# A change to a kernel

A Trainium2 kernel in raw Bass. Each change is traced through the code before it is run; then its result is given, and at the end why.

## The inputs

From the reference program:

~~~python
kernel_name = 'mk_flamingo_gated_d1_seqx_r4_2a2c68'
~~~

The reference program's inputs, by name, type and shape:

~~~text
x: float32 [4, 1024, 256]
ctx_1024: float32 [4, 77, 256]
g_xattn: float32 [1]
g_ffn: float32 [1]
L0_xattn_W_q: float32 [256, 256]
L0_xattn_b_q: float32 [256]
L0_xattn_W_k: float32 [256, 256]
L0_xattn_b_k: float32 [256]
L0_xattn_W_v: float32 [256, 256]
L0_xattn_b_v: float32 [256]
L0_xattn_W_o: float32 [256, 256]
L0_xattn_b_o: float32 [256]
L0_ffn_ln_g: float32 [256]
L0_ffn_ln_b: float32 [256]
L0_ffn_Wr: float32 [256, 7]
L0_ffn_W1: float32 [7, 256, 1024]
L0_ffn_W3: float32 [7, 256, 1024]
L0_ffn_W2: float32 [7, 1024, 256]
L0_ffn_W1s: float32 [256, 1024]
L0_ffn_W3s: float32 [256, 1024]
L0_ffn_W2s: float32 [1024, 256]
~~~

## The kernel

This version passes the check below. Parts that the changes do not touch are left out, as marked.

~~~python
from contextlib import ExitStack
import concourse.bass as bass
import concourse.mybir as mybir
F32 = mybir.dt.float32
F32R = mybir.dt.float32r
I32 = mybir.dt.int32
U32 = mybir.dt.uint32
ALU = mybir.AluOpType
ACT = mybir.ActivationFunctionType
AX = mybir.AxisListType
P = 128
B, S, D = 4, 1024, 256
SK = 77
H, DH = 16, 16
FF = 1024
E = 7
CAP = 732
EPS = 1e-5
T = B * S
N = 512
TT = N // P
NB = T // N
KD = D // P
NF = FF // P
NPAIR = H // 2
NG = H // 4
RT = 122
NR = CAP // RT
HALF = CAP // 2
NTT = T // P
NSL = E * NR
WCOLS = KD * FF
PIECE = 512
NPIECE = 3 * WCOLS // PIECE
RING = 4
# ... lines 36 to 42 stand in the diff
TABLE_AT = 4
NSTEP0 = WCOLS // PIECE
MAX_HEADS = ((0, 6), (6, 12), (12, 16))
class Turn:
    def __init__(self, i, c):
        self.i, self.c = i, c
        self.n = i * 2 + c
    def at(self, n):
        return isinstance(self.n, int) and self.n == n
    def next(self):
        return Turn(self.i, 1) if self.c == 0 else Turn(self.i + 1, 0)
    def prev(self):
        return Turn(self.i, 0) if self.c == 1 else Turn(self.i - 1, 1)
def first_period(do, b):
    n = b.next()
    do("project_keys")
    do("norm", b)
# ... lines 60 to 90 stand in the diff
        do(step, n, *args)
    def up(k):
        do("up", f, k)
# ... lines 94 to 101 stand in the diff
    up(2)
    do("project", b)
    nxt("queries")
    nxt("stack")
    do("norm2", b)
    down(0)
    down(1)
    nxt("maxima", 0)
    up(3)
    do("transpose_z", b)
    up(4)
    down(2)
    do("logits", b)
    up(5)
    do("logits_T", b)
    down(3)
    nxt("maxima", 1)
    up(6)
    nxt("maxima", 2)
    down(4)
    down(5)
    nxt("maxima", 3)
    up(7)
    nxt("maxima_T")
    nxt("stack_maxima")
    down(6)
    do("last_hidden", f)
    nxt("first_scores")
    if not b.at(NB - 2):
        do("norm", n.next())
    down(7)
    do("shared_out", f)
def last_period(do, b):
    f = b.prev()
    def up(n, e=f):
# ... lines 137 to 143 stand in the diff
    up(2)
    do("project", b)
    do("norm2", b)
    down(0)
    down(1)
# ... lines 149 to 153 left out
    do("logits", b)
    down(3)
    up(6)
    do("logits_T", b)
# ... lines 158 to 179 left out
    down(NF - 1, b)
    do("shared_out", b)
def token_blocks(eng, steps):
    def do(step, *args):
        if step in steps:
# ... lines 185 to 194 stand in the diff
    with eng.Fori(0, E // 2) as i:
        expert(Turn(i, 0))
        expert(Turn(i, 1))
    expert(Turn(E // 2, 0))
def val_at(par, j):
    return DH * j + 64 * par
def den_at(par, j):
    return DH * j + 64 * (1 - par)
# ... lines 203 to 208 stand in the diff
    def did(self, ins):
        self.k += 1
        ins.then_inc(self.sem, 1)
    def wait(self):
        self.eng.wait_ge(self.sem, self.base + self.k)
def build(nc, a, out):
# ... lines 215 to 230 left out
    W0 = ar(0, 2, 3, WCOLS)
# ... lines 232 to 235 left out
    qst = ar(80, NPAIR, N)
    kst = ar(96, NPAIR, 2, SK)
    kbd = ar(101, KD, 8, SK)
    hTs = [ar(130, 2, KD, N), ar(106, 2, KD, N)]
    gT = ar(114, 2, RING, N)
    ctx_s = ar(114, 2, KD, B * SK)
    k_s = ar(119, 2, KD, B * SK)
    xe = [ar(130, 2, KD, CAP), ar(96, 2, KD, CAP)]
    wrs = sb("router_split", [P, KD, 2 * E], F32R)
    mtr = sb("row_max_T", [H, N], F32R)
    AF = sb("float_data", [P, 48 * KB], F32)
# ... lines 247 to 260 left out
    zb = af(36, TT, D)
    att = zb.rearrange("p a b -> p (a b)").rearrange("p (k n) -> p k n", k=KD)
# ... lines 263 to 269 left out
    hf = rc
    watt_stage = af(8, 4, 2 * D)
    sh_stage = [af(32, WCOLS // 2), af(40, WCOLS // 2), gf.rearrange("p a n -> p (a n)")]
    ctx_f = af(36, KD, B, SK)
    ident = sb("ident", [P, P])
# ... lines 275 to 277 left out
    lgs = sb("logits_T", [2 * E, N])
# ... lines 279 to 282 left out
    lng = sb("ln_gain", [P, KD])
    lnb = sb("ln_bias", [P, KD])
# ... lines 285 to 295 left out
    mx = sb("row_max", [P, TT, H])
# ... lines 297 to 302 left out
    bank = [ctx.enter_context(nc.psum_tensor(f"bank{j}", [P, 512], F32)) for j in range(8)]
    kscr = nc.dram_tensor("k_scratch", (2, D, B * SK), F32).ap()
    zscr = nc.dram_tensor("z_scratch", (T, D), F32).ap()
    at = {}
# ... lines 307 to 311 left out
        at[region_kb] = off + n
# ... lines 313 to 332 left out
    scores_ready exp_done pv_done recip_done attn_done ah_ready al_ready oproj_ready x1_ready mv2_ready rstd2_pre rstd2_ready
    z_ready z_stored zT_ready hh_ready hf_ready hl_ready lg_ready lgs_ready lgT_ready lg_done
# ... lines 335 to 338 left out
    sig = {n: sem(n) for n in names}
# ... lines 340 to 357 left out
        before = 32 if buf == 0 else 0
        return buf, (e.i * 3 + order.index((e.c, m)) + 1) * 16 + before
    def q_of(b):
        return hTs[0] if b.at(0) else qT
    def apart(eng):
        eng.sem_inc(sig["passed"], 1)
    block = ctx.enter_context(nc.Block())
    @block.sync
    def _(sp):
# ... lines 367 to 378 left out
        def project_keys():
            sp.wait_ge(sig["k_lo"], KD)
            for j in range(2):
                sp.dma_start(kscr[j].rearrange("(k p) t -> p k t", p=P), k_s[:, j].bitcast(F32)).then_inc(sig["k_stored"], 16)
        def load_shared(h):
            if h >= 3:
                sp.wait_ge(sig["wsplit_lo"], NSTEP0 + 2 * (h - 2))
            m, part = h // 2, h % 2
            kk = wsv[m].shape[1] // 2
            sp.dma_start(sh_stage[h % 3].rearrange("p (k f) -> p k f", k=kk), wsv[m][:, part * kk:(part + 1) * kk])\
# ... lines 389 to 396 stand in the diff
            if b.c == 0:
                bt = b.i
                sp.wait_ge(sig["zeros_ready"], 1)
                sp.wait_ge(sig["m_done"], b.n * TT)
                kd = kscr.rearrange("s (g j d) (b t) -> s j d g b t", g=KD, j=8, b=B)
                for j in range(8):
                    src = k_s[16 * j:16 * j + 16, 0, :, 0:SK].bitcast(F32) if b.at(0) else kd[0, j, :, :, bt, :]
                    sp.dma_start(kbd[16 * j:16 * j + 16, :, j, :].bitcast(F32), src).then_inc(sig["kbd_loaded"], 16)
                sp.wait_ge(sig["k_stored"], 32)
                sp.wait_ge(sig["scores_ready"], b.n * NPAIR)
# ... lines 407 to 411 left out
        def stack_queries(b):
            sp.wait_ge(sig["qh_ready"], (b.n + 1) * KD)
            if b.at(1):
                sp.wait_ge(sig["scores_ready"], NPAIR)
            for r in range(4):
                for base in (0, 64):
                    sp.dma_start(qst[base:base + 32, r::4, :].bitcast(F32), q_of(b)[32 * r:32 * r + 32, 0].bitcast(F32)).then_inc(sig["qst_loaded"], 16)
            sp.wait_ge(sig["ql_ready"], (b.n + 1) * KD)
            for r in range(4):
                sp.dma_start(qst[32:64, r::4, :].bitcast(F32), q_of(b)[32 * r:32 * r + 32, 1].bitcast(F32)).then_inc(sig["qst_loaded"], 16)
        def stack_maxima(b):
            sp.wait_ge(sig["mtr_ready"], b.n + 1)
            for r0, r1, loaded in ((0, 2, sig["qst_loaded"]), (2, NPAIR, sig["qst_rest_loaded"])):
                sp.dma_start(qst[96:112, r0:r1, :].bitcast(F32),
                             mtr[:, :].bitcast(F32).unsqueeze(1).broadcast_to([H, r1 - r0, N])).then_inc(loaded, 16)
        def store_z(b):
            sp.wait_ge(sig["z_ready"], (b.n + 1) * TT)
            sp.dma_start(z_rows[b.n], zb).then_inc(sig["z_stored"], 16)
            if not (b.at(NB - 2) or b.at(NB - 1)):
                sp.dma_start(xb[b.c], x_rows[b.n + 2]).then_inc(x_loaded[b.c], 16)
        def store_out(b):
            if b.at(NB - 1):
# ... lines 434 to 436 left out
        def load_weights(e):
            for j in range(3):
                sp.wait_ge(sig["wsplit_lo"], (e.n * 3 + 3 + j) * NSTEP0)
# ... lines 440 to 442 left out
        def expert(e):
            if not e.at(E - 1):
                load_weights(e.next())
        def first_weights(b):
            store_z(b)
            if b.at(NB - 1):
                load_weights(Turn(0, 0))
        token_blocks(sp, {"project_keys": project_keys, "keys": load_keys, "stack": stack_queries,
                          "stack_maxima": stack_maxima, "norm2": first_weights, "scores": load_more_shared,
                          "shared_out": store_out})
        with_experts(sp, expert)
        for c in range(2):
            sp.wait_ge(out_stored[c], 16 * NB // 2 + 16 * c)
        sp.wait_ge(sig["scattered"], 16 * NR * E)
    @block.gpsimd
    def _(pool):
        st = Steps(pool, sig["pool_const"], 0)
        def do(ins):
            st.did(ins)
            st.wait()
        pool.sem_inc(sig["ye_free"], 1)
        do(pool.memset(ident[:, :], 0.0))
        pool.affine_select(out=ident[:, :], in_=ident[:, :], compare_op=ALU.not_equal, fill=1.0, base=0,
# ... lines 466 to 469 left out
        do(pool.affine_select(out=kneg, in_=kneg.bitcast(F32), compare_op=ALU.not_equal, fill=-1.0, base=0,
                              pattern=[[-1, H], [0, SK]], channel_multiplier=1))
# ... lines 472 to 474 left out
        do(pool.affine_select(out=lower[:, :], in_=mones[:, :], compare_op=ALU.is_gt, fill=0.0, base=0,
                              pattern=[[1, P]], channel_multiplier=-1))
        do(pool.memset(vst[0:SK], 0.0))
        for par in range(2):
            for j in range(4):
                do(pool.memset(vst[0:SK, :, par, j, den_at(par, j):den_at(par, j) + DH], 1.0))
        pool.memset(passed[:, :], 0.0).then_inc(sig["ones_ready"], 1)
        def norm(b):
            pool.wait_ge(sig["rstd_ready"], b.n)
            pool.wait_ge(sig["mv_ready"], b.n + 1)
            apart(pool)
            pool.tensor_scalar(vs[0][:, :], mv[0][:, :, 1], EPS, None, ALU.add).then_inc(sig["rstd_pre"], 1)
            pool.wait_ge(sig["rstd_pre"], b.n + 1)
            pool.tensor_tensor(rstd[0][:, :], vs[0][:, :], nhalf[:, :], ALU.pow).then_inc(sig["rstd_ready"], 1)
            pool.wait_ge(sig["xn_ready"], (b.n + 1) * TT)
# ... lines 490 to 496 stand in the diff
                pool.tensor_tensor(aT[:, 1, k], att[:, k], aT[:, 0, k].bitcast(F32), ALU.subtract)\
                    .then_inc(sig["al_ready"], 1)
        def stationary_values(b):
            if b.c == 0:
                if b.at(0):
                    pool.wait_ge(sig["v_ready"], B)
                pool.wait_ge(sig["pv_done"], b.n * NPAIR)
                for par in range(2):
                    for j in range(4):
                        src = vall[0:SK, b.i, :].rearrange("t (g w j d) -> t g w j d", g=2, w=2, j=4)[:, :, par, j, :]
                        pool.tensor_copy(vst[0:SK, :, par, j, val_at(par, j):val_at(par, j) + DH], src)\
                            .then_inc(sig["vst_ready"], 1)
                        pool.wait_ge(sig["vst_ready"], b.i * 8 + par * 4 + j + 1)
        def norm2(b):
# ... lines 511 to 513 left out
            pool.tensor_scalar(vs[1][:, :], mv[1][:, :, 1], 1.0 + EPS, EPS * EPS, ALU.mult, ALU.add)\
# ... lines 515 to 517 left out
        def route_const(ch):
            if ch > 0:
                return
            pool.wait_ge(sig["lg_done"], NB)
            pool.wait_ge(sig["z_stored"], 16 * NB)
            pool.iota(r_em8, pattern=[[0, NTT], [1, E]], base=-8, channel_multiplier=0,
# ... lines 524 to 531 left out
            for n in range(NPIECE):
                m, j = n // 4, n % 4
                cols = slice(j * PIECE, (j + 1) * PIECE)
                pool.wait_ge(sig["wsplit_hi"], 4 * NSTEP0 + n + 1)
                pool.tensor_tensor(W1_[:, 1, m, cols], stage[matrix(Turn(0, 0), m)[0]][:, cols],
                                   W1_[:, 0, m, cols].bitcast(F32), ALU.subtract).then_inc(sig["wsplit_lo"], 1)
        def onehot_values():
# ... lines 539 to 541 left out
            for n in range(0, 2 * NTT, OHV):
                v = r_val[n // OHV % 2]
                pool.wait_ge(sig["oh_column"], n // OHV + 1)
                pool.tensor_tensor(v[:, :, 0], v[:, :, 1], wide(r_tok[:, n % NTT:n % NTT + OHV]), ALU.mult)\
                    .then_inc(sig["oh_val"], 1)
                pool.wait_ge(sig["oh_val"], n // OHV * 2 + 1)
                pool.tensor_tensor(v[:, :, 1], v[:, :, 1], wide(gall[:, n:n + OHV]), ALU.mult).then_inc(sig["oh_val"], 1)
# ... lines 549 to 559 left out
        for c in range(2):
            pool.wait_ge(out_stored[c], 16 * NB // 2 + 16 * c)
        def expert(e):
# ... lines 563 to 565 left out
            for half in range(2):
                pool.wait_ge(sig["acc_done"], T // P + (e.n * 2 + half + 1) * (NR // 2))
                apart(pool)
                for t in range(half * NR // 2, (half + 1) * NR // 2):
                    pool.indirect_dma_start(out2, bass.IndirectOffsetOnAxis(ap=sidx[e.c][0:RT, t:t + 1].bitcast(U32), axis=0),
                                            ye[0:RT, t, :], None, bounds_check=T - 1, oob_is_err=False,
                                            compute_op=ALU.add).then_inc(sig["scattered"], 16)
# ... lines 573 to 576 left out
    def _(act):
# ... lines 578 to 584 left out
        const(lng[:, :], a["L0_ffn_ln_g"].rearrange("(k p) -> p k", p=P), small=True)
        const(lnb[:, :], a["L0_ffn_ln_b"].rearrange("(k p) -> p k", p=P), small=True)
        const(wrf[:, :, :], a["L0_ffn_Wr"].rearrange("(k p) e -> p k e", p=P))
        const(bvb[:, :], a["L0_xattn_b_v"].partition_broadcast(SK))
# ... lines 589 to 592 left out
        def split_attention(j):
            act.copy(wat[:, 0, j], watt_stage[:, j]).then_inc(sig["wsplit_hi"], 1)
        def project_keys():
            act.wait_ge(sig["ctx_loaded"], 16 * KD)
            act.copy(ctx_s[:, 0], ctx_f.rearrange("p k b t -> p k (b t)")).then_inc(sig["ctx_hi"], 1)
# ... lines 598 to 604 left out
            for k in range(KD):
                act.wait_ge(sig["kps_ready"], k + 1)
                act.activation(k_s[:, 0, k], bank[k][:, 0:B * SK], ACT.Identity, bias=bk[:, k:k + 1])\
                   .then_inc(sig["k_hi"], 1)
        def project_values():
# ... lines 610 to 612 left out
            act.copy(wrs[:, :, 0:E], wrf[:, :, :]).then_inc(sig["wr_hi"], 1)
        def split_shared(h):
            act.wait_ge(shared_loaded[h % 3], 16 * (h // 3 + 1))
            for j in range(2):
                m, col = h // 2, (h % 2 * 2 + j) * PIECE
                act.copy(W0[:, 0, m, col:col + PIECE], sh_stage[h % 3][:, j * PIECE:(j + 1) * PIECE])\
                   .then_inc(sig["wsplit_hi"], 1)
        def transpose_x(b):
            for k in range(KD):
                act.wait_ge(sig["xT_ready"], b.n * KD + k + 1)
                act.copy(xT[:, 0, k], bank[6 + k][:, :]).then_inc(sig["xh_ready"], 1)
        def queries(b):
            for k in range(KD):
                act.wait_ge(sig["q_ready"], b.n * KD + k + 1)
                act.activation(q_of(b)[:, 0, k], bank[4 + k][:, :], ACT.Identity, bias=bq[:, k:k + 1])\
                   .then_inc(sig["qh_ready"], 1)
        def maxima_T(b):
            act.wait_ge(sig["mT_ready"], b.n + 1)
# ... lines 631 to 637 stand in the diff
                act.wait_ge(sig["pv_done"], b.n * NPAIR + p - 1)
            for w in range(2):
                last = act.activation(prob[p % 2][0:SK, w], bank[2 * (p % 2) + w][0:SK, :], ACT.Exp, scale=DH ** -0.5)
            last.then_inc(sig["exp_done"], 1)
# ... lines 642 to 652 stand in the diff
            act.wait_ge(sig["attn_done"], (b.n + 1) * NG)
            act.copy(q_of(b)[:, 0, 1], att[:, 1]).then_inc(sig["ah_ready"], 1)
# ... lines 655 to 665 stand in the diff
        def up(b, f):
            act.wait_ge(sig["a_ready"], b.n * NF + f + 1)
            if f >= 2:
                act.wait_ge(sig["gmul_done"], b.n * NF + f - 1)
# ... lines 670 to 674 left out
        def split_piece(e, n):
# ... lines 676 to 679 left out
            dst = (W1_ if e.c == 0 else W0)[:, 0, m, j * PIECE:(j + 1) * PIECE]
            act.copy(dst, stage[buf][:, j * PIECE:(j + 1) * PIECE]).then_inc(sig["wsplit_hi"], 1)
        def xe_hi(e, g):
            k, half = g % KD, g // KD
            ps = bank[XE_BANK[g] if e.at(0) else 7]
            act.wait_ge(sig["xeT_ready"], e.n * 4 + g + 1)
            act.activation(xe[e.c][:, 0, k, half * HALF:(half + 1) * HALF], ps[:, 0:HALF], ACT.Identity,
                           bias=lnb[:, k:k + 1], scale=lng[:, k:k + 1]).then_inc(sig["xe_hi"], 1)
        def first_pieces(k):
            for n in range(3 * k, 3 * k + 3):
                split_piece(Turn(0, 0), n)
# ... lines 691 to 699 left out
        def store_last(b):
            if b.at(NB - 1):
                act.wait_ge(sig["acc_done"], NB * TT)
                act.dma_start(out_rows[b.n], x1[b.c]).then_inc(out_stored[b.c], 16)
        def first_tokens():
            for g in range(4):
                xe_hi(Turn(0, 0), g)
        token_blocks(act, {"project_keys": project_keys, "project_values": project_values,
                           "first_scores": first_scores, "scores": scores, "attention_hi": attention_hi,
                           "transpose_x": transpose_x, "queries": queries, "maxima_T": maxima_T,
                           "transpose_z": transpose_z, "logits": logits, "up": up, "last_hidden": last_hidden,
                           "choose": choose, "count": count, "place": place,
                           "first_tokens": first_tokens, "shared_out": store_last})
        def expert(e):
            base = NB * NF + e.n * 2 * NF
            for n in range(2 * NF + 1):
# ... lines 716 to 721 left out
                if n >= 1:
                    act.wait_ge(sig["gmul_done"], base + n)
                    act.copy(gT[:, 0, (n - 1) % RING, 0:HALF], gf[:, (n - 1) % 2, 0:HALF]).then_inc(sig["gh_ready"], 1)
                if not e.at(E - 1) and n < NPIECE:
                    split_piece(e.next(), n)
                if not e.at(E - 1) and n in XT_AT:
                    xe_hi(e.next(), XT_AT.index(n))
        with_experts(act, expert)
    @block.vector
    def _(dve):
        def split_attention(n, j):
            dve.wait_ge(sig["wsplit_hi"], n + 1)
            dve.tensor_tensor(wat[:, 1, j], watt_stage[:, j], wat[:, 0, j].bitcast(F32), ALU.subtract)\
               .then_inc(sig["wsplit_lo"], 1)
        def project_keys():
            dve.wait_ge(sig["ctx_hi"], 1)
            dve.tensor_tensor(ctx_s[:, 1], ctx_f.rearrange("p k b t -> p k (b t)"), ctx_s[:, 0].bitcast(F32),
                              ALU.subtract).then_inc(sig["ctx_lo"], 1)
            split_attention(0, 1)
            split_attention(1, 0)
        def keys_lo():
            for k in range(KD):
                dve.wait_ge(sig["k_hi"], k + 1)
                dve.scalar_tensor_tensor(out=k_s[:, 1, k], in0=bank[k][:, 0:B * SK], scalar=bk[:, k:k + 1],
                                         in1=k_s[:, 0, k].bitcast(F32), op0=ALU.add, op1=ALU.subtract)\
                   .then_inc(sig["k_lo"], 1)
            dve.wait_ge(sig["tanh_done"], 2)
            dve.tensor_scalar(tbo[:, :], tbo[:, :], tgx[:, 0:1], None, ALU.mult).then_inc(sig["tbo_ready"], 1)
        def project_values():
            split_attention(2, 2)
            split_attention(3, 3)
            dve.wait_ge(sig["wr_hi"], 1)
            dve.tensor_tensor(wrs[:, :, E:2 * E], wrf[:, :, :], wrs[:, :, 0:E].bitcast(F32), ALU.subtract)\
               .then_inc(sig["wr_ready"], 1)
            for b in range(B):
# ... lines 757 to 768 stand in the diff
            st.wait()
            apart(dve)
            for t in range(TT):
                last = dve.bn_aggr(mv[which][:, t], stt[which][:, t])
# ... lines 773 to 775 left out
        def norm(b):
# ... lines 777 to 784 left out
            for t in range(TT):
                dve.tensor_scalar(xn[:, t], xb[b.c][:, t], mv[0][:, t, 0:1], rstd[0][:, t:t + 1], ALU.subtract, ALU.mult)\
                   .then_inc(sig["xn_ready"], 1)
        def transpose_x(b):
            for k in range(KD):
                dve.wait_ge(sig["xh_ready"], b.n * KD + k + 1)
                dve.tensor_tensor(xT[:, 1, k], bank[6 + k][:, :], xT[:, 0, k].bitcast(F32), ALU.subtract)\
                   .then_inc(sig["xl_ready"], 1)
        def queries(b):
            for k in range(KD):
                dve.wait_ge(sig["qh_ready"], b.n * KD + k + 1)
                dve.scalar_tensor_tensor(out=q_of(b)[:, 1, k], in0=bank[4 + k][:, :], scalar=bq[:, k:k + 1],
                                         in1=q_of(b)[:, 0, k].bitcast(F32), op0=ALU.add, op1=ALU.subtract)\
                   .then_inc(sig["ql_ready"], 1)
        def maxima(b, t):
# ... lines 800 to 821 stand in the diff
            dve.wait_ge(out_stored[b.c], b.i * 16 + 16 * b.c)
            for t in range(TT):
                dve.wait_ge(sig["oproj_ready"], b.n * TT + t + 1)
                dve.scalar_tensor_tensor(out=x1[b.c][:, t], in0=bank[3 + t % 3][:, 0:D], scalar=tgx[:, 0:1],
                                         in1=xb[b.c][:, t], op0=ALU.mult, op1=ALU.add).then_inc(sig["x1_ready"], 1)
            dve.wait_ge(sig["x1_ready"], (b.n + 1) * TT)
# ... lines 828 to 830 left out
        def norm2(b):
            dve.wait_ge(sig["rstd2_ready"], b.n + 1)
            dve.wait_ge(sig["mv2_ready"], b.n + 1)
            dve.wait_ge(sig["dve_s2"], (b.n + 1) * 7)
            for t in range(TT):
# ... lines 836 to 845 stand in the diff
                   .then_inc(sig["hl_ready"], 1)
# ... lines 847 to 853 stand in the diff
               .then_inc(sig["gl_ready"], 1)
        def up(b, f):
            dve.wait_ge(sig["b_ready"], b.n * NF + f + 1)
            dve.wait_ge(sig["sil_done"], b.n * NF + f + 1)
            if f >= 2:
                dve.wait_ge(sig["gl_ready"], b.n * NF + f - 1)
            dve.tensor_tensor(gf[:, f % 2], bank[(2 * f + 1) % 3][:, :], sil[f % 2], ALU.mult)\
# ... lines 861 to 865 left out
        def shared_out(b):
            for t in range(TT):
                dve.wait_ge(sig["acc_ready"], b.n * TT + t // 2 * 2 + 2)
                dve.scalar_tensor_tensor(out=x1[b.c][:, t], in0=bank[6 + t // 2][:, t % 2 * D:t % 2 * D + D],
                                         scalar=tgf[:, 0:1], in1=x1[b.c][:, t], op0=ALU.mult, op1=ALU.add)\
                   .then_inc(sig["acc_done"], 1)
        rst = Steps(dve, sig["route_step"], 0)
        def do(ins):
            rst.did(ins)
            rst.wait()
        def choose(ch):
            fl = lambda v: v.rearrange("p t e -> p (t e)")
            bc = lambda v: v.unsqueeze(2).broadcast_to([P, NTT, E])
            if ch == 0:
                dve.wait_ge(sig["lg_done"], NB)
                dve.wait_ge(sig["r_const"], 5)
                do(dve.tensor_tensor(r_lg, lgall[:, :, 0:E], lgall[:, :, E:2 * E], ALU.add))
            else:
                do(dve.scalar_tensor_tensor(out=fl(r_lg), in0=fl(r_oh[:, 0]), scalar=-3e38, in1=fl(r_lg),
                                            op0=ALU.mult, op1=ALU.add))
            do(dve.tensor_reduce(r_m[:, ch], r_lg, AX.X, ALU.max))
            do(dve.tensor_tensor(r_tmp, r_lg, bc(r_m[:, ch]), ALU.is_equal))
            do(dve.tensor_tensor(r_tmp, r_tmp, r_em8, ALU.mult))
            do(dve.tensor_reduce(r_i[:, ch], r_tmp, AX.X, ALU.min))
            do(dve.tensor_tensor(r_oh[:, ch], r_em8, bc(r_i[:, ch]), ALU.is_equal))
            if ch == 1:
                dve.tensor_tensor(r_d, r_m[:, 1], r_m[:, 0], ALU.subtract).then_inc(sig["r_onehots"], 1)
        def count():
            dve.wait_ge(sig["rexp_done"], 1)
            do(dve.tensor_scalar(r_d, r_e2, 1.0, None, ALU.add))
            do(dve.reciprocal(r_g[:, 0], r_d))
            do(dve.tensor_scalar(r_g[:, 0], r_g[:, 0], tgf[:, 0:1], None, ALU.mult))
            do(dve.tensor_tensor(r_g[:, 1], r_g[:, 0], r_e2, ALU.mult))
            dve.wait_ge(sig["r_counts"], 2)
            do(dve.tensor_copy(r_tot, bank[4][:, 0:2 * NTT * E].rearrange("p (t e) -> p t e", e=E)))
            for e in range(E):
                rst.did(dve.tensor_tensor_scan(r_inc[:, :, e], r_ones, r_tot[:, :, e], 0.0, ALU.mult, ALU.add))
            rst.wait()
            do(dve.tensor_tensor(r_inc, r_inc, r_tot, ALU.subtract))
            do(dve.tensor_tensor(r_inc, bank[3][:, 0:2 * NTT * E].rearrange("p (t e) -> p t e", e=E), r_inc, ALU.add))
            do(dve.tensor_tensor(r_inc, r_inc, r_oh.rearrange("p c t e -> p (c t) e"), ALU.mult))
            do(dve.tensor_reduce(r_pos, r_inc, AX.X, ALU.add))
# ... lines 908 to 939 left out
        def table():
# ... lines 941 to 946 left out
            dve.tensor_tensor(tabs[0:RT, :], tk[0:RT], r_val[0][0:RT, 0, 1], ALU.add).then_inc(sig["tab_done"], 1)
            dve.wait_ge(sig["tab_done"], 1)
            dve.tensor_copy(gidx[0:RT, :], tabg[0:RT, 0:NR]).then_inc(sig["gather_idx"], 1)
        def xe_lo(e, g):
            k, half = g % KD, g // KD
# ... lines 952 to 971 left out
        def split_piece(e, n):
            m, j = n // 4, n % 4
            buf, _ = matrix(e, m)
            dve.wait_ge(sig["wsplit_hi"], e.n * NPIECE + 4 * NSTEP0 + n + 1)
            w = W1_ if e.c == 0 else W0
            cols = slice(j * PIECE, (j + 1) * PIECE)
            dve.tensor_tensor(w[:, 1, m, cols], stage[buf][:, cols], w[:, 0, m, cols].bitcast(F32), ALU.subtract)\
               .then_inc(sig["wsplit_lo"], 1)
        def y_out(e, half):
# ... lines 981 to 983 left out
            for t in range(NR // 2):
                dve.wait_ge(sig["acc_ready"], T // P + (e.n * 2 + half) * (NR // 2) + t + 1)
                r = half * (NR // 2) + t
                dve.tensor_scalar(ye[0:RT, r, :], bank[4 + t][0:RT, 0:D], gw[e.c][0:RT, r:r + 1], None, ALU.mult)\
                   .then_inc(sig["acc_done"], 1)
        def expert(e):
            base = NB * NF + e.n * 2 * NF
            dve.wait_ge(sig["acc_done"], T // P + e.n * NR)
            index_now(e)
            if not e.at(E - 1):
                dve.wait_ge(sig["gathered"], (e.n + 1) * NR * 16)
                dve.tensor_copy(gidx[0:RT, :], tabg[0:RT, bass.ds((e.n + 1) * NR, NR)]).then_inc(sig["gather_idx"], 1)
            for n in range(2 * NF + 1):
                if n < 2 * NF:
# ... lines 998 to 1000 left out
                    dve.tensor_tensor(gf[:, n % 2, 0:HALF], bank[2 * (n % 2) + 1][:, 0:HALF], sil[n % 2][:, 0:HALF],
                                      ALU.mult).then_inc(sig["gmul_done"], 1)
                if n >= 1:
                    dve.wait_ge(sig["gh_ready"], base + n)
                    dve.tensor_tensor(gT[:, 1, (n - 1) % RING, 0:HALF], gf[:, (n - 1) % 2, 0:HALF],
                                      gT[:, 0, (n - 1) % RING, 0:HALF].bitcast(F32), ALU.subtract)\
                       .then_inc(sig["gl_ready"], 1)
                if not e.at(E - 1) and n < NPIECE:
                    split_piece(e.next(), n)
                if not e.at(E - 1) and n in XT_AT:
                    xe_lo(e.next(), XT_AT.index(n))
# ... lines 1012 to 1016 left out
    def _(pe):
# ... lines 1018 to 1021 left out
        def project_keys():
            pe.wait_ge(sig["ctx_lo"], 1)
            pe.wait_ge(sig["wsplit_lo"], 1)
            for m in range(KD):
                for k in range(KD):
                    last = three(bank[m][:, 0:B * SK], [wat[:, j, 1, k, m * P:(m + 1) * P] for j in range(2)],
                                 [ctx_s[:, j, k] for j in range(2)], k == 0, k == KD - 1)
                last.then_inc(sig["kps_ready"], 1)
        def project_values():
            pe.wait_ge(sig["wsplit_lo"], NSTEP0 - 1)
            for b in range(B):
                if b >= 2:
                    pe.wait_ge(sig["v_ready"], b - 1)
                for k in range(KD):
                    last = three(bank[2 + b % 2][0:SK, 0:D], [ctx_s[:, j, k, b * SK:(b + 1) * SK] for j in range(2)],
                                 [wat[:, j, 2, k] for j in range(2)], k == 0, k == KD - 1)
                last.then_inc(sig["vps_ready"], 1)
# ... lines 1039 to 1044 stand in the diff
                        pe.wait_ge(sig["xn_ready"], b.n * TT + t + 1)
                    mm = pe.transpose(bank[6 + k][:, t * P:(t + 1) * P], xn[:, t, k * P:(k + 1) * P], ident[:, :])
                mm.then_inc(sig["xT_ready"], 1)
        def queries(b):
            pe.wait_ge(sig["xl_ready"], (b.n + 1) * KD)
# ... lines 1050 to 1056 stand in the diff
                for k in range(KD):
                    mm = three(bank[4 + m][:, :], [wat[:, j, 0, k, m * P:(m + 1) * P] for j in range(2)],
# ... lines 1059 to 1096 stand in the diff
            pe.wait_ge(sig["exp_done"], b.n * NPAIR + p + 1)
            for w in range(2):
                h = 2 * p + w
                g, j = h // 4, h % 4
                mm = pe.matmul(bank[4 + g % 2][:, :], vst[0:SK, g // 2, g % 2, j, :], prob[p % 2][0:SK, w],
                               start=(j == 0), stop=(j == 3))
            mm.then_inc(sig["pv_done"], 1)
        def pair_scores(b, p):
            for w in range(2):
                mm = pe.matmul(bank[2 * (p % 2) + w][0:SK, :], kst[0:112, p, w, :], qst[0:112, p, :], start=True, stop=True)
            mm.then_inc(sig["scores_ready"], 1)
        def first_scores(b):
# ... lines 1109 to 1132 stand in the diff
                for k in range(KD):
                    mm = three(bank[3 + t % 3][:, 0:D], [q_of(b)[:, j, k, t * P:(t + 1) * P] for j in range(2)],
# ... lines 1135 to 1147 stand in the diff
                pe.wait_ge(sig["wr_ready"], 1)
# ... lines 1149 to 1165 stand in the diff
            for w, ready in ((0, sig["a_ready"]), (1, sig["b_ready"])):
                if w == 0 and f >= 2:
                    pe.wait_ge(sig["gmul_done"], b.n * NF + f - 1)
                if w == 1 and f >= 1:
                    pe.wait_ge(sig["sil_done"], b.n * NF + f)
                for k in range(KD):
                    mm = three(bank[(2 * f + w) % 3][:, :],
                               [W0[:, j, w, k * FF + f * P:k * FF + (f + 1) * P] for j in range(2)],
                               [hTs[b.c][:, j, k] for j in range(2)], k == 0, k == KD - 1)
                mm.then_inc(ready, 1)
        def down(b, f):
            pe.wait_ge(sig["gl_ready"], b.n * NF + f + 1)
            for t in range(TT):
                o = bank[6 + t // 2][:, t % 2 * D:t % 2 * D + D]
                lhs = [gT[:, j, f % RING, t * P:(t + 1) * P] for j in range(2)]
                rhs = [W0[:, j, 2, f * D:(f + 1) * D] for j in range(2)]
                pe.matmul(o, lhs[0], rhs[0], start=(f == 0 and t % 2 == 0), stop=False, skip_group_check=True)
                pe.matmul(o, lhs[0], rhs[1], start=False, stop=False, skip_group_check=True)
                mm = pe.matmul(o, lhs[1], rhs[0], start=False, stop=(f == NF - 1), skip_group_check=True)
                if f == NF - 1:
                    mm.then_inc(sig["acc_ready"], 1)
        def count():
            pe.wait_ge(sig["r_onehots"], 1)
            oh = r_oh.rearrange("p c t e -> p (c t e)")
            pe.matmul(bank[3][:, 0:2 * NTT * E], lower[:, :], oh, start=True, stop=True).then_inc(sig["r_counts"], 1)
            pe.matmul(bank[4][:, 0:2 * NTT * E], mones[:, :], oh, start=True, stop=True).then_inc(sig["r_counts"], 1)
        def place(k):
            for n in range(*placed(k)):
                pe.wait_ge(sig["oh_row"], n + 1)
                pe.wait_ge(sig["oh_val"], 2 * (n // OHV + 1))
                mm = pe.matmul(bank[5][0:RT, 0:2 * NSL], r_row[:, n % OHB],
                               r_val[n // OHV % 2][:, n % OHV].rearrange("p a b -> p (a b)"),
                               start=(n == 0), stop=(n == 2 * NTT - 1))
                mm.then_inc(sig["oh_used"], 1)
        def xpose(e, g):
            k, half = g % KD, g // KD
# ... lines 1202 to 1205 left out
            for t in range(NR // 2):
                mm = pe.transpose(ps[:, t * RT:(t + 1) * RT], xg[0:RT, half * (NR // 2) + t, k * P:(k + 1) * P],
                                  ident[0:RT, 0:RT])
            mm.then_inc(sig["xeT_ready"], 1)
        def first_tokens():
            for g in range(4):
                xpose(Turn(0, 0), g)
        token_blocks(pe, {"project_keys": project_keys, "project_values": project_values, "transpose_x": transpose_x, "queries": queries, "maxima": maxima, "maxima_T": maxima_T,
                          "first_scores": first_scores, "scores": scores, "project": project, "transpose_z": transpose_z, "logits": logits,
                          "logits_T": logits_T, "up": up, "down": down, "count": count, "place": place,
                          "first_tokens": first_tokens})
        def expert(e):
            base = NB * NF + e.n * 2 * NF
            w = W1_ if e.c == 0 else W0
            def down(n):
                half, f = n // NF, n % NF
                pe.wait_ge(sig["gl_ready"], base + n + 1)
                if f == 0:
                    pe.wait_ge(sig["acc_done"], T // P + (e.n * 2 + half) * (NR // 2))
                for t in range(NR // 2):
                    mm = three(bank[4 + t][0:RT, 0:D], [gT[:, j, n % RING, t * RT:(t + 1) * RT] for j in range(2)],
                               [w[:, j, 2, f * D:(f + 1) * D] for j in range(2)], f == 0, f == NF - 1)
                    if f == NF - 1:
                        mm.then_inc(sig["acc_ready"], 1)
            pe.wait_ge(sig["wsplit_lo"], e.n * NPIECE + 4 * NSTEP0 + NPIECE)
            pe.wait_ge(sig["xe_lo"], e.n * 4 + 4)
            pe.wait_ge(sig["gmul_done"], base)
            pe.wait_ge(sig["gmul_done"], NB * NF)
            for n in range(2 * NF):
                half, f = n // NF, n % NF
                if n >= 2:
                    pe.wait_ge(sig["gmul_done"], base + n - 1)
                for m, ready in ((0, sig["a_ready"]), (1, sig["b_ready"])):
                    for k in range(KD):
                        mm = three(bank[2 * (n % 2) + m][:, 0:HALF],
# ... lines 1241 to 1243 left out
                    mm.then_inc(ready, 1)
# ... lines 1245 to 1273 left out
~~~

## The check

Each version is built for the chip and then run in the instruction-level simulator with its race detector on. The run must end, and the outputs must be finite and agree with the reference within bounds. A version can fail by a data race, a semaphore race, a deadlock, NaN or inf, wrong values, a read of memory that it has not written, or a refusal by the build. The simulator fills memory that was never written with NaN and refuses most reads of bytes that still belong to an earlier tile.

## Change 1, to the kernel above

~~~diff
--- before.py
+++ after.py
@@ -36,7 +36,6 @@
 NCONST = 9
 NQST = 13
 XE_BANK = (3, 4, 5, 1)
-MT_BANK = (3, 6)
 XT_AT = (6, 8, 10, 12)
 OHB = 4
 OHV = 8
@@ -60,31 +59,29 @@
     do("keys_lo")
     do("transpose_x", b)
     do("queries", b)
+    do("project_values")
     do("norm", n)
-    do("project_values")
     do("keys", b)
     do("stack", b)
-    do("transpose_x", n)
-    do("queries", n)
     for t in range(TT):
         do("maxima", b, t)
     do("maxima_T", b)
     do("stack_maxima", b)
+    do("transpose_x", n)
+    do("queries", n)
+    do("first_scores", b)
+    for half in range(2):
+        do("scores", b, half)
+    do("stack", n)
     for t in range(TT):
         do("maxima", n, t)
-    do("first_scores", b)
-    do("maxima_T", n)
-    do("scores", b)
-    do("stack", n)
-    do("stack_maxima", n)
-    do("first_scores", n)
     do("attention_hi", b)
     do("project", b)
+    do("maxima_T", n)
+    do("stack_maxima", n)
     do("norm2", b)
-    do("transpose_z", b)
+    do("first_scores", n)
     do("norm", n.next())
-    do("logits", b)
-    do("logits_T", b)
 def period(do, b):
     n, f = b.next(), b.prev()
     def nxt(step, *args):
@@ -94,8 +91,15 @@
     def down(k):
         do("down", f, k)
     nxt("keys")
-    do("scores", b)
+    do("scores", b, 0)
+    if b.at(1):
+        do("transpose_z", f)
+    do("scores", b, 1)
+    if b.at(1):
+        do("logits", f)
     up(0)
+    if b.at(1):
+        do("logits_T", f)
     nxt("transpose_x")
     do("attention_hi", b)
     up(1)
@@ -137,7 +141,8 @@
         do("up", e, n)
     def down(n, e=f):
         do("down", e, n)
-    do("scores", b)
+    do("scores", b, 0)
+    do("scores", b, 1)
     up(0)
     up(1)
     do("attention_hi", b)
@@ -185,10 +190,10 @@
             steps[step](*args)
     start, end = Turn(0, 0), Turn(NB // 2 - 1, 1)
     first_period(do, start)
-    with eng.Fori(0, NB // 2 - 2) as i:
+    period(do, start.next())
+    with eng.Fori(1, NB // 2 - 1) as i:
+        period(do, Turn(i, 0))
         period(do, Turn(i, 1))
-        period(do, Turn(i + 1, 0))
-    period(do, Turn(NB // 2 - 2, 1))
     period(do, Turn(NB // 2 - 1, 0))
     last_period(do, end)
 def with_experts(eng, expert):
@@ -203,6 +208,14 @@
 def placed(k):
     each = -(-2 * NTT // (TABLE_AT - 1))
     return min(max(k - 2, 0) * each, 2 * NTT), min(max(k - 1, 0) * each, 2 * NTT)
+def max_bank(b, t):
+    if b.at(0):
+        return 0 if t % 2 else 3
+    return 0 if b.at(1) else 3
+def maxT_bank(b):
+    return 6 if b.at(1) else 3
+def z_bank(b):
+    return 6 if b.at(0) else 3
 class Steps:
     def __init__(self, eng, sem, base):
         self.eng, self.sem, self.base, self.k = eng, sem, base, 0
@@ -389,8 +402,8 @@
               .then_inc(shared_loaded[h % 3], 16)
         for h in range(3):
             load_shared(h)
-        def load_more_shared(b):
-            if b.at(0):
+        def load_more_shared(b, half):
+            if b.at(0) and half == 0:
                 for h in range(3, 6):
                     load_shared(h)
         def load_keys(b):
@@ -490,7 +503,17 @@
             pool.wait_ge(sig["tbo_ready"], 1)
             for t in range(TT):
                 pool.tensor_tensor(xb[b.c][:, t], xb[b.c][:, t], tbo[:, :], ALU.add).then_inc(sig["xb_ready"], 1)
-        def attention_lo(b):
+        def split_shared():
+            for n in range(NPIECE):
+                m, col, h = n // NSTEP0, n % NSTEP0 * PIECE, n // 2
+                pool.wait_ge(sig["wsplit_hi"], NSTEP0 + n + 1)
+                pool.tensor_tensor(W0[:, 1, m, col:col + PIECE], sh_stage[h % 3][:, n % 2 * PIECE:(n % 2 + 1) * PIECE],
+                                   W0[:, 0, m, col:col + PIECE].bitcast(F32), ALU.subtract).then_inc(sig["wsplit_lo"], 1)
+        def attention_lo(b, half):
+            if half == 0:
+                if b.at(0):
+                    split_shared()
+                return
             for k in range(KD):
                 pool.wait_ge(sig["ah_ready"], b.n * KD + k + 1)
                 aT = q_of(b)
@@ -631,7 +654,7 @@
             if b.at(1):
                 act.wait_ge(sig["qst_loaded"], 16 * NQST)
                 act.wait_ge(sig["qst_rest_loaded"], 16)
-            act.copy(mtr[:, :], bank[MT_BANK[b.at(1)]][0:H, :]).then_inc(sig["mtr_ready"], 1)
+            act.copy(mtr[:, :], bank[maxT_bank(b)][0:H, :]).then_inc(sig["mtr_ready"], 1)
         def exps(b, p):
             act.wait_ge(sig["scores_ready"], b.n * NPAIR + p + 1)
             if p >= 2:
@@ -642,11 +665,13 @@
         def first_scores(b):
             for p in range(2):
                 exps(b, p)
-        def scores(b):
-            for p in range(2, NPAIR):
+        def scores(b, half):
+            for p in range(2 + 2 * half, 4 + 4 * half):
                 exps(b, p)
                 if b.at(0):
                     split_shared(p - 2)
+            if half == 0:
+                return
             act.wait_ge(sig["attn_done"], b.n * NG + 2)
             act.copy(q_of(b)[:, 0, 0], att[:, 0]).then_inc(sig["ah_ready"], 1)
         def attention_hi(b):
@@ -655,11 +680,11 @@
         def transpose_z(b):
             for k in range(KD):
                 act.wait_ge(sig["zT_ready"], b.n * KD + k + 1)
-                act.activation(hTs[b.c][:, 0, k], bank[3 + k][:, :], ACT.Identity, bias=lnb[:, k:k + 1],
+                act.activation(hTs[b.c][:, 0, k], bank[z_bank(b) + k][:, :], ACT.Identity, bias=lnb[:, k:k + 1],
                                scale=lng[:, k:k + 1]).then_inc(sig["hh_ready"], 1)
         def logits(b):
             act.wait_ge(sig["lg_ready"], b.n + 1)
-            act.copy(lgs[:, :], bank[5][0:2 * E, :]).then_inc(sig["lgs_ready"], 1)
+            act.copy(lgs[:, :], bank[6 if b.at(0) else 5][0:2 * E, :]).then_inc(sig["lgs_ready"], 1)
         def hidden_hi(b, f):
             act.wait_ge(sig["gmul_done"], b.n * NF + f + 1)
             act.copy(gT[:, 0, f % RING], gf[:, f % 2]).then_inc(sig["gh_ready"], 1)
@@ -757,12 +782,6 @@
                 dve.wait_ge(sig["vps_ready"], b + 1)
                 dve.tensor_tensor(vall[0:SK, b], bank[2 + b % 2][0:SK, 0:D], bvb[:, :], ALU.add)\
                    .then_inc(sig["v_ready"], 1)
-        def split_shared(h):
-            for j in range(2):
-                m, col = h // 2, (h % 2 * 2 + j) * PIECE
-                dve.wait_ge(sig["wsplit_hi"], NSTEP0 + 2 * h + j + 1)
-                dve.tensor_tensor(W0[:, 1, m, col:col + PIECE], sh_stage[h % 3][:, j * PIECE:(j + 1) * PIECE],
-                                  W0[:, 0, m, col:col + PIECE].bitcast(F32), ALU.subtract).then_inc(sig["wsplit_lo"], 1)
         def norm_stats(st, which, src, ready):
             for t in range(TT):
                 st.did(dve.bn_stats(stt[which][:, t], src[:, t]))
@@ -800,22 +819,20 @@
             dve.wait_ge(sig["m_ready"], b.n * TT + t + 1)
             for j, (h0, h1) in enumerate(MAX_HEADS):
                 last = dve.tensor_reduce(mx[:, t, h0:h1],
-                                         bank[3 + j][:, 0:(h1 - h0) * SK].rearrange("p (h t) -> p h t", t=SK), AX.X, ALU.max)
+                                         bank[max_bank(b, t) + j][:, 0:(h1 - h0) * SK].rearrange("p (h t) -> p h t", t=SK), AX.X, ALU.max)
             last.then_inc(sig["m_done"], 1)
-        def scores(b):
+        def scores(b, half):
             dve.wait_ge(sig["z_stored"], b.n * 16)
-            for g in range(NG):
+            for g in range(2 * half, 2 * half + 2):
                 dve.wait_ge(sig["pv_done"], b.n * NPAIR + 2 * g + 2)
-                dve.wait_ge(sig["hl_ready"], b.n * KD)
+                if not b.at(1) or half == 1:
+                    dve.wait_ge(sig["hl_ready"], b.n * KD)
                 dve.wait_ge(sig["attn_done"], b.n * NG + g)
                 va, dn = (slice(0, 64), slice(64, 128)) if g % 2 == 0 else (slice(64, 128), slice(0, 64))
                 dve.reciprocal(rc[va, :], bank[4 + g % 2][dn, :]).then_inc(sig["recip_done"], 1)
                 dve.wait_ge(sig["recip_done"], b.n * NG + g + 1)
                 dve.tensor_tensor(att[va, g // 2], bank[4 + g % 2][va, :], rc[va, :], ALU.mult)\
                    .then_inc(sig["attn_done"], 1)
-                if b.at(0) and g < 3:
-                    for h in (2 * g, 2 * g + 1):
-                        split_shared(h)
         def project(b):
             st = Steps(dve, sig["dve_s2"], b.n * 7)
             dve.wait_ge(sig["xb_ready"], (b.n + 1) * TT)
@@ -836,10 +853,12 @@
                 dve.tensor_scalar(zb[:, t], x1[b.c][:, t], mv[1][:, t, 0:1], rstd[1][:, t:t + 1], ALU.subtract, ALU.mult)\
                    .then_inc(sig["z_ready"], 1)
         def transpose_z(b):
+            if b.at(0):
+                dve.wait_ge(sig["attn_done"], NG + 2)
             for k in range(KD):
                 dve.wait_ge(sig["hl_ready"], b.n * KD + k)
                 dve.wait_ge(sig["hh_ready"], b.n * KD + k + 1)
-                dve.tensor_scalar(hf[:, :], bank[3 + k][:, :], lng[:, k:k + 1], lnb[:, k:k + 1], ALU.mult, ALU.add)\
+                dve.tensor_scalar(hf[:, :], bank[z_bank(b) + k][:, :], lng[:, k:k + 1], lnb[:, k:k + 1], ALU.mult, ALU.add)\
                    .then_inc(sig["hf_ready"], 1)
                 dve.wait_ge(sig["hf_ready"], b.n * KD + k + 1)
                 dve.tensor_tensor(hTs[b.c][:, 1, k], hf[:, :], hTs[b.c][:, 0, k].bitcast(F32), ALU.subtract)\
@@ -847,7 +866,7 @@
         def logits_T(b):
             dve.wait_ge(sig["lgT_ready"], b.n + 1)
             dve.tensor_copy(lgall[:, bass.ds(b.n * TT, TT), :],
-                            bank[3][:, 0:64].rearrange("p (t e) -> p t e", t=TT)[:, :, 0:2 * E]).then_inc(sig["lg_done"], 1)
+                            bank[7 if b.at(0) else 3][:, 0:64].rearrange("p (t e) -> p t e", t=TT)[:, :, 0:2 * E]).then_inc(sig["lg_done"], 1)
         def hidden_lo(b, f):
             dve.wait_ge(sig["gh_ready"], b.n * NF + f + 1)
             dve.tensor_tensor(gT[:, 1, f % RING], gf[:, f % 2], gT[:, 0, f % RING].bitcast(F32), ALU.subtract)\
@@ -1039,6 +1058,8 @@
         def transpose_x(b):
             if b.at(0):
                 pe.wait_ge(sig["ident_ready"], 1)
+            if b.at(2):
+                pe.wait_ge(sig["lg_done"], 1)
             for k in range(KD):
                 for t in range(TT):
                     if k == 0:
@@ -1050,7 +1071,7 @@
             if b.at(0):
                 pe.wait_ge(sig["wsplit_lo"], 2)
             elif b.at(1):
-                pe.wait_ge(sig["ql_ready"], KD)
+                pe.wait_ge(sig["m_done"], TT)
             else:
                 pe.wait_ge(sig["x1_ready"], b.n * TT - 1)
             for m in range(KD):
@@ -1059,38 +1080,44 @@
                                [xT[:, j, k] for j in range(2)], k == 0, k == KD - 1)
                 mm.then_inc(sig["q_ready"], 1)
         def maxima(b, t):
-            if t == 0:
-                if not b.at(0) and not b.at(1):
-                    pe.wait_ge(sig["x1_ready"], b.n * TT)
-                if b.at(0):
+            if b.at(0):
+                if t == 0:
                     pe.wait_ge(sig["v_ready"], B)
+                    pe.wait_ge(sig["k_lo"], KD)
+                    pe.wait_ge(sig["ql_ready"], KD)
+                    pe.wait_ge(sig["kbd_loaded"], 128)
+                elif t >= 2:
+                    pe.wait_ge(sig["m_done"], t - 1)
+            elif b.at(1):
+                pe.wait_ge(sig["m_done"], TT + t)
+                if t == 0:
                     pe.wait_ge(sig["ql_ready"], 2 * KD)
-                elif b.at(1):
-                    pe.wait_ge(sig["mtr_ready"], 1)
-                else:
-                    pe.wait_ge(sig["ql_ready"], (b.n + 1) * KD)
-                if b.c == 0:
-                    pe.wait_ge(sig["kbd_loaded"], (b.i + 1) * 128)
             else:
                 pe.wait_ge(sig["m_done"], b.n * TT + t)
-            if t == 1 and not b.at(0) and not b.at(1):
-                pe.wait_ge(sig["lg_done"], b.n)
+                if t == 0:
+                    pe.wait_ge(sig["x1_ready"], b.n * TT)
+                    pe.wait_ge(sig["ql_ready"], (b.n + 1) * KD)
+                    if b.c == 0:
+                        pe.wait_ge(sig["kbd_loaded"], (b.i + 1) * 128)
+                if t == 1:
+                    pe.wait_ge(sig["lg_done"], b.n)
             for j, (h0, h1) in enumerate(MAX_HEADS):
                 for k in range(KD):
                     g0, g1 = max(h0, 8 * k), min(h1, 8 * k + 8)
                     if g0 < g1:
-                        mm = pe.matmul(bank[3 + j][:, (g0 - h0) * SK:(g1 - h0) * SK], q_of(b)[:, 0, k, t * P:(t + 1) * P],
+                        mm = pe.matmul(bank[max_bank(b, t) + j][:, (g0 - h0) * SK:(g1 - h0) * SK], q_of(b)[:, 0, k, t * P:(t + 1) * P],
                                        kbd[:, k, g0 - 8 * k:g1 - 8 * k, :], start=True, stop=True)
             mm.then_inc(sig["m_ready"], 1)
         def maxima_T(b):
             pe.wait_ge(sig["m_done"], (b.n + 1) * TT)
             for t in range(TT):
-                mm = pe.transpose(bank[MT_BANK[b.at(1)]][0:H, t * P:(t + 1) * P], mx[:, t], ident[:, :])
+                mm = pe.transpose(bank[maxT_bank(b)][0:H, t * P:(t + 1) * P], mx[:, t], ident[:, :])
             mm.then_inc(sig["mT_ready"], 1)
         def pv(b, p):
             if p == 0:
                 if b.at(0):
                     pe.wait_ge(sig["ones_ready"], 1)
+                    pe.wait_ge(sig["ql_ready"], 2 * KD)
                 pe.wait_ge(sig["vst_ready"], (b.i + 1) * 8)
             if p % 2 == 0 and p >= 4:
                 pe.wait_ge(sig["attn_done"], b.n * NG + p // 2 - 1)
@@ -1109,24 +1136,25 @@
             pe.wait_ge(sig["qst_loaded"], (b.n + 1) * 16 * NQST)
             if b.c == 0:
                 pe.wait_ge(sig["kst_loaded"], (b.i + 1) * 96)
-            if b.at(0):
-                pe.wait_ge(sig["m_done"], 2 * TT)
-            if not (b.at(0) or b.at(1)):
+            if b.at(0) or b.at(1):
+                pe.wait_ge(sig["m_done"], (b.n + 1) * TT)
+                pe.wait_ge(sig["x1_ready"], b.n * TT)
+            else:
                 pe.wait_ge(sig["gmul_done"], (b.n - 1) * NF)
             for p in range(2):
                 pair_scores(b, p)
-        def scores(b):
-            pv(b, 0)
-            pe.wait_ge(sig["qst_rest_loaded"], (b.n + 1) * 16)
-            for p in range(2, NPAIR):
+        def scores(b, half):
+            if half == 0:
+                pv(b, 0)
+                pe.wait_ge(sig["qst_rest_loaded"], (b.n + 1) * 16)
+            for p in range(2 + 2 * half, 4 + 4 * half):
                 pe.wait_ge(sig["exp_done"], b.n * NPAIR + p - 1)
                 pair_scores(b, p)
                 pv(b, p - 1)
-            pv(b, NPAIR - 1)
+            if half == 1:
+                pv(b, NPAIR - 1)
         def project(b):
             pe.wait_ge(sig["al_ready"], (b.n + 1) * KD)
-            if b.at(0):
-                pe.wait_ge(sig["exp_done"], NPAIR + 2)
             for t in range(TT):
                 if t >= 3:
                     pe.wait_ge(sig["x1_ready"], b.n * TT + t - 2)
@@ -1135,13 +1163,15 @@
                                [wat[:, j, 3, k] for j in range(2)], k == 0, k == KD - 1)
                 mm.then_inc(sig["oproj_ready"], 1)
         def transpose_z(b):
-            if not b.at(NB - 1):
+            if b.at(0):
+                pe.wait_ge(sig["mtr_ready"], 2)
+            elif not b.at(NB - 1):
                 pe.wait_ge(sig["m_done"], (b.n + 1) * TT + 1)
             for k in range(KD):
                 for t in range(TT):
                     if k == 0:
                         pe.wait_ge(sig["z_ready"], b.n * TT + t + 1)
-                    mm = pe.transpose(bank[3 + k][:, t * P:(t + 1) * P], zb[:, t, k * P:(k + 1) * P], ident[:, :])
+                    mm = pe.transpose(bank[z_bank(b) + k][:, t * P:(t + 1) * P], zb[:, t, k * P:(k + 1) * P], ident[:, :])
                 mm.then_inc(sig["zT_ready"], 1)
         def logits(b):
             if b.at(0):
@@ -1149,17 +1179,15 @@
             pe.wait_ge(sig["hl_ready"], (b.n + 1) * KD)
             for k in range(KD):
                 for j in range(2):
-                    mm = pe.matmul(bank[5][0:2 * E, :], wrs[:, k, :], hTs[b.c][:, j, k], start=(k + j == 0),
+                    mm = pe.matmul(bank[6 if b.at(0) else 5][0:2 * E, :], wrs[:, k, :], hTs[b.c][:, j, k], start=(k + j == 0),
                                    stop=(k + j == 2))
             mm.then_inc(sig["lg_ready"], 1)
         def logits_T(b):
             pe.wait_ge(sig["lgs_ready"], b.n + 1)
             apart(pe)
             for t in range(TT):
-                mm = pe.transpose(bank[3][:, 16 * t:16 * t + 2 * E], lgs[:, t * P:(t + 1) * P], ident[0:2 * E, 0:2 * E])
+                mm = pe.transpose(bank[7 if b.at(0) else 3][:, 16 * t:16 * t + 2 * E], lgs[:, t * P:(t + 1) * P], ident[0:2 * E, 0:2 * E])
             mm.then_inc(sig["lgT_ready"], 1)
-            if b.at(0):
-                pe.wait_ge(sig["lg_done"], 1)
         def up(b, f):
             if b.at(0) and f == 0:
                 pe.wait_ge(sig["wsplit_lo"], 4 * NSTEP0)
~~~

### Trace

1. Hunks in order.
 - `MT_BANK` goes; `max_bank`, `maxT_bank` and `z_bank` replace fixed banks.
 - `first_period` is reordered. Block 1's x-transpose and queries move after block 0's maxima, and `transpose_z`, `logits`, `logits_T` of block 0 leave it.
 - `period` splits `scores` into halves and, when `b.at(1)`, runs `transpose_z(f)`, `logits(f)`, `logits_T(f)` between them and `up(0)`.
 - The driver runs period 1 in Python, loops i=1..2, then runs period 6 and `last_period`.
 - SP's `load_more_shared` takes `half`.
 - Pool takes over the W0 low split, incrementing `wsplit_lo`; `attention_lo` takes `half`.
 - ACT: banks and halves. DVE: `split_shared` is removed, `scores` is halved, the `hl_ready` wait is conditional, and `attn_done` is waited in `transpose_z(0)`.
 - PE: waits in `transpose_x`, `queries`, `maxima`, `pv`, `first_scores`, `project`, `transpose_z` and `logits_T`; bank 6/7 for block 0's z, logits and transposed logits.

2. Driver. NB=8, so `Fori(1, 3)` gives blocks 2,3 and 4,5. Period 1 comes before, period 6 and block 7 after. Each block occurs once. In the loop `n` is not an int, so `at` is false; in period 1, `b.at(1)` is true and `f=Turn(0,0)`, an int, so `b.at(0)` holds in its steps. `n.next()` there is `Turn(1,0)`, n=2, so `b.at(2)` is reached.

3. Maxima of block 0. t=0 uses banks 3,4,5; t=1 uses 0,1,2; t=2 uses 3,4,5 with `m_done>=1`; t=3 uses 0,1,2 with `m_done>=2`. Could t=1 meet keys in banks 0,1 or values in 2? The t=0 waits `v_ready>=4`, `k_lo>=2` and `ql_ready>=2` precede it on PE, and `k_lo` follows `k_hi`. Those reads are finished.

4. Block 1's queries into banks 4,5. `m_done>=TT` means all of block 0's maxima were read. The new `pv` wait `ql_ready>=2*KD` then holds bank 4 until both query evacuations are done.

5. `first_scores(0)` writes banks 0..3. Bank 3 held `maxima_T(0)`, read by ACT's copy. `qst_loaded>=208` needs 8+4+1 = 13 loads, the last of which waits `mtr_ready`; the copy is finished. `maxima(1)` uses banks 0..2 after `pv(7)` waited `exp_done>=8`, so the exponentials have read them.

6. `project(0)` lost `exp_done>=NPAIR+2`. Banks 3,4,5 there: `first_scores(1)` now comes later and waits `x1_ready>=4`; bank 3's last exponential was covered by `exp_done>=8`. Banks 4,5 are read by DVE before `attn_done`, which `ah_ready` and `al_ready` follow.

7. Pool split. n=0..11: m=n//4, col=n%4*512, stage h=n//2, half n%2. DVE's old h,j gives n=2h+j with the same columns. Operands are in SBUF, which GpSimd may touch. `wsplit_lo` has two incrementing engines: are DVE's four attention increments before Pool's? Pool waits `wsplit_hi>=5`, from ACT after `scores_ready`, after PE's `v_ready>=4`; DVE issues its `v_ready` additions after `split_attention(3, 3)`, each with its own completion increment on a FIFO queue. SP's wait of 6, 8 or 10 cannot be met by a mixture out of order.

8. SP in `scores(0,0)` blocks at h=5 until `wsplit_lo>=10`, needing ACT's h=2 copy at p=4 in half 1. PE and DVE half 1 of block 0 need no later SP step, so it moves on to `stack(1)`.

9. Halves in period 1. PE half 0: `pv(0)`, pair 2, `pv(1)`, pair 3, `pv(2)`. Then `transpose_z(0)`. Half 1: pair 4, `pv(3)`, and so on. DVE half 0 covers g=0 (`pv_done>=10`) and g=1 (`pv_done>=12`). The latter needs `pv(3)`, which PE issues after `transpose_z(0)`. Can that lock? PE's `transpose_z(0)` waits `mtr_ready>=2` and `z_ready`, both already due; ACT's `transpose_z(0)` waits `zT_ready`. PE reaches `pv(3)`, then DVE's g=1 runs; `pv(4)` wants `attn_done>=5` and `pv(6)` wants 6, both supplied. DVE's `attn_done>=NG+2` in `transpose_z(0)` is met by g=0 and 1. No cycle shows.

10. `hf = rc`. In period 1, `hf` is written after `attn_done>=6`, so the g=1 read of `rc` is done; half 1 waits `hl_ready>=2`, so `hf` has been read before `rc` is rewritten. Skipping `hl_ready` in half 0 is sound for `rc`.

11. Was `hl_ready` also protecting something else? `att = zb.rearrange(...)`: `att` and `zb` are the same 4 KiB per partition. `att[:,0]` is the first 512 floats, which is `zb[:, 0:2, :]`. `norm2(0)` fills `zb` with block 0's z in the first period. PE reads it in `transpose_z(0)` by `pe.transpose(..., zb[:, t, k * P:(k + 1) * P], ident)`, now in period 1 after `scores(1,0)`.

12. DVE's `scores(1,0)`, g=0: waits `z_stored>=16` (the store to DRAM only), `pv_done>=10`, `attn_done>=4`. `hl_ready` is skipped since `b.at(1)` and `half==0`. It then issues `tensor_tensor(att[va, g // 2], ...)` on partitions 0..63 of `att[:,0]`, i.e. `zb[0:64, 0:2, :]`.

13. Does anything put that write after PE's reads? `pv_done=10` is posted by `pv(1)`, before `pv(2)` and before `transpose_z(0)` in PE's order. `recip_done` is DVE's own. No wait names `zT_ready`. On PE's side `transpose_z(0)` waits `mtr_ready>=2` and `z_ready`, neither of which concerns g=0's `attn_done`. So the DVE write and the PE read of tokens 0..255, partitions 0..63, are unordered. The Trainium skill's architecture page says engines run in parallel and only a semaphore orders them. Formerly `transpose_z(0)` preceded block 1's scores and `hl_ready>=2` closed exactly this.

14. For g=1, `pv_done>=12` follows `pv(3)`, which follows the transposes on PE, where matmuls complete in program order. Only g=0 is exposed. For blocks 2 and up `hl_ready>=2b` still stands before g=0.

15. Remaining banks. `transpose_z(0)` in 6,7: bank 6 held `maxima_T(1)`, copied by `mtr_ready>=2`. `logits(0)` in 6 waits `hl_ready>=2`. `logits_T(0)` in 7 follows `lgs_ready`, and `transpose_x(2)` waits `lg_done>=1`. Pool's token-block map and some allocations are left out; nothing rests on them.

16. Weighing. The bank choices and semaphore counts traced hold, and no lock was found. The fault is the shared `zb`/`att` buffer in period 1: g=0's attention write is not ordered with block 0's z-transposes. It would also put wrong values into block 0's hidden state if the write landed first, but the race detector should name the conflict before outputs are compared. The forecast is a data race.

Verdict before the run: it fails with a data race (chance of passing: 5 in 100).

### Result

The version failed with a data race.

~~~text
RaceCondition: Single-core race (core 0)
WRITE(float_data) without proper synchronization with prior op READ(float_data) which is PE instruction #187, but this WRITE is only synchronized with PE instructions through #182.
Prior Instruction I-4522 :  PE Matmult wait:S[z_ready]>=1 out=[dt.float32@bank6_set:[[512, 128], [1, 128]]] in=[dt.float32@ident_set:[[128, 128], [1, 128]], dt.float32@float_data_set+9216:[[12288, 128], [1, 128]]] start_tensor_calc=True stop_tensor_calc=True is_transpose=True tile_size=(128, 128) tile_position=(0, 0) 
Current Instruction I-2367 : DVE TensorTensor wait:S[recip_done]>=5 out=[dt.float32@float_data_set+9216:[[12288, 64], [1, 512]]] in=[dt.float32@bank4_set:[[512, 64], [1, 512]], dt.float32@recip_den_set:[[512, 64], [1, 512]]] op=AluOpType.mult  update:S[attn_done]++1
~~~

## Trying a fix

Steps 11 to 13 found this: `float_data_set+9216` is KB 36, the shared `zb`/`att`; the 64-partition DVE TensorTensor after `S[recip_done]>=5` is g=0 of block 1, and PE #187 the first z-transpose. PE #182 is consistent with `pv(1)`, four matmuls earlier. DVE needs `zT_ready>=KD`.

~~~diff
--- before.py
+++ after.py
@@ -828,4 +828,6 @@
                 if not b.at(1) or half == 1:
                     dve.wait_ge(sig["hl_ready"], b.n * KD)
+                else:
+                    dve.wait_ge(sig["zT_ready"], KD)
                 dve.wait_ge(sig["attn_done"], b.n * NG + g)
                 va, dn = (slice(0, 64), slice(64, 128)) if g % 2 == 0 else (slice(64, 128), slice(0, 64))
~~~

Block 0's transposes post `zT_ready` twice, so `KD` puts the g=0 write after every read of `zb`. PE reaches them through `pv(0)` to `pv(2)`, which need ACT's exponentials but no `attn_done` of block 1, so no cycle forms. Block 1's later increments come from the same engine in order. The remaining risk is a second fault hidden by the early stop, in the reordered banks or left-out lines. Chance of passing: 77 in 100.

The patched version passed the check.

The run confirms that `zT_ready` at `KD` removes the race and opens no lock; no chip ran the patched version. It is a cure that keeps the change's order and gives up the overlap of g=0 with `pv(2)` and the transposes. The same wait between `reciprocal` and `tensor_tensor` would serve too, since only the latter writes `att`. "four matmuls earlier" is wrong: #182 is five before #187, with four matmuls between. `KD` covers PE's reads of `zb` only; the read of `zb` by the store to DRAM is covered by the `z_stored` wait.

## Why change 1 failed

Before the change, block 0's z-transposes came ahead of block 1's `scores` step, and the unconditional `hl_ready` wait held each attention write behind PE's reads of the earlier block's z. The deciding rule, from the Trainium skill's architecture page, is that engines run in parallel and only a semaphore orders them. A chip could therefore put attention values into block 0's z.

The trace in hindsight. The forecast was right by the right cause, found in steps 11 to 13.

Two side statements are false. Step 1 puts `logits_T` "between them and `up(0)`"; the code issues `logits_T(f)` after `up(0)`. Step 2 says "`n.next()` there is `Turn(1,0)`"; in period 1 `n` itself is `Turn(1,0)`, and `n.next()` is `Turn(1,1)`, n=3. Neither touches the finding.

The race stopped the failing run before step 9's lock question was settled. The patched version keeps that order, with one more wait on DVE, and ran to the end, so it bears out that step's finding of no cycle. Its pass also leaves steps 3 to 8 without an objection from the simulator.

To carry over. When a step is moved past another engine's work, or a wait is dropped or made conditional, list every buffer that the old order or the wait guarded, aliased views included, and check that some remaining wait still orders each conflicting pair of accesses.
